# A change to a kernel

A Trainium2 kernel in raw Bass. Each change is traced through the code before it is run; then its result is given, and at the end why.

## The inputs

From the reference program:

~~~python
kernel_name = 'mk_vit_tower_postln_d2_tok_img1024_r4_d89858'
~~~

The reference program's inputs, by name, type and shape:

~~~text
x: float32 [16, 96, 96, 3]
L0_tok_W_proj: float32 [256, 768]
L0_tok_b_proj: float32 [256]
L0_tok_pos_emb: float32 [36, 256]
L0_attn_Wk: float32 [256, 256]
L0_attn_Wq: float32 [256, 256]
L0_attn_Wv: float32 [256, 256]
L0_attn_Wu: float32 [256, 256]
L0_attn_kln_w: float32 [16]
L0_attn_kln_b: float32 [16]
L0_attn_qln_w: float32 [16]
L0_attn_qln_b: float32 [16]
L0_ffn_cn_w1: float32 [256, 256]
L0_ffn_cn_b1: float32 [256]
L0_ffn_cn_w2: float32 [256, 128]
L0_ffn_cn_b2: float32 [128]
L0_ffn_cn_w3: float32 [128, 64]
L0_ffn_cn_b3: float32 [64]
L0_ffn_cn_w4: float32 [64, 1]
L0_ffn_cn_b4: float32 [1]
L0_ffn_gc_w1: float32 [256, 128]
L0_ffn_gc_b1: float32 [128]
L0_ffn_gc_w2: float32 [128, 64]
L0_ffn_gc_b2: float32 [64]
L0_ffn_gc_w3: float32 [64, 1]
L0_ffn_gc_b3: float32 [1]
L0_ffn_adaptive_range: float32 [1]
L1_attn_Wq: float32 [256, 256]
L1_attn_bq: float32 [256]
L1_attn_Wk: float32 [256, 256]
L1_attn_bk: float32 [256]
L1_attn_Wv: float32 [256, 256]
L1_attn_bv: float32 [256]
L1_attn_Wo: float32 [256, 256]
L1_attn_bo: float32 [256]
L1_ffn_Wr: float32 [256, 64]
L1_ffn_br: float32 [64]
L1_ffn_Wup: float32 [64, 256, 64]
L1_ffn_bup: float32 [64, 64]
L1_ffn_Wgate: float32 [64, 256, 64]
L1_ffn_bgate: float32 [64, 64]
L1_ffn_Wdown: float32 [64, 64, 256]
L1_ffn_bdown: float32 [64, 256]
~~~

## The kernel

This version passes the check below. Parts that the changes do not touch are left out, as marked.

~~~python
from contextlib import ExitStack
import numpy as np
import concourse.bass as bass
from concourse import mybir
F32 = mybir.dt.float32
F32R = mybir.dt.float32r
ALU = mybir.AluOpType
ACT = mybir.ActivationFunctionType
AX = mybir.AxisListType
P = 128
B, SEQ, E = 16, 36, 256
NT = B * SEQ
HALF = NT // 2
EC = E // P
# ... lines 15 to 20 left out
PAIRS = B // 2
# ... lines 22 to 32 left out
CYCLES = 3
# ... lines 34 to 74 left out
    half = HD // 2
# ... lines 76 to 87 left out
def build(nc, d, out):
    ctx = ExitStack()
    with ctx:
# ... lines 91 to 94 left out
        ps = ctx.enter_context(nc.psum_tensor("ps", [P, 8, 512], F32))
# ... lines 96 to 114 left out
        ha = sb("ha", [P, EC, NT])
        hb = sb("hb", [P, EC, NT])
        res = sb("res", [P, EC, NT])
        xc = sb("xc", [P, EC, NT])
# ... lines 119 to 132 left out
        sq = part(tmp, 0, EC, NT)
        sd = part(tmp, EC * NT, EC, NT)
        rs = part(tmp, 2 * EC * NT, EC, NT)
# ... lines 136 to 147 left out
        cx = sb("cx", [P, EC, NT])
# ... lines 149 to 153 left out
        gsum = sb("gsum", [P, EC, B])
        gg1 = sb("gg1", [P, B])
        gg2 = sb("gg2", [64, B])
        gth = sb("gth", [P, B])
        gco = sb("gco", [P, 2])
# ... lines 159 to 198 left out
        before = xc[:].rearrange("p c n -> p (c n)")[:, 0:2 * NT - NX]
# ... lines 200 to 208 left out
        def C(name, rows=P):
            a, n = CST[name]
            return cst[0:rows, a:a + n]
        def par_col(name, rows=P):
            return par[0:rows, PCOL[name]:PCOL[name] + 1]
# ... lines 214 to 220 left out
        s_ld_gc = sem("s_ld_gc")
# ... lines 222 to 254 left out
        s_s_read = sem("s_s_read")
        s_sub_ready = sem("s_sub_ready")
# ... lines 257 to 264 left out
        s_u_psum = sem("s_u_psum")
        s_r_ready = sem("s_r_ready")
        s_mean_psum = sem("s_mean_psum")
        s_xc_ready = sem("s_xc_ready")
        s_sqn_ready = sem("s_sqn_ready")
        s_var_psum = sem("s_var_psum")
        s_sdn_ready = sem("s_sdn_ready")
        s_x_ready = sem("s_x_ready")
        s_pool_ready = sem("s_pool_ready")
        s_gsum_ready = sem("s_gsum_ready")
        s_g1p = sem("s_g1p")
        s_g1r = sem("s_g1r")
        s_g2p = sem("s_g2p")
        s_g2r = sem("s_g2r")
        s_g3p = sem("s_g3p")
        s_g3r = sem("s_g3r")
        s_l1p = sem("s_l1p")
        s_l1r = sem("s_l1r")
# ... lines 283 to 288 left out
        s_f_ready = sem("s_f_ready")
# ... lines 290 to 333 left out
        def hs_(half):
            return slice(half * HALF, (half + 1) * HALF)
        def split(ap):
            return ap.rearrange("p (b t) -> p b t", t=SEQ)
        @block.sync
        def _(sp):
            sp.dma_start(cst[:], d["cst"]).then_inc(s_ld_cst, 16)
            sp.dma_start(par[:], d["par"]).then_inc(s_ld_par, 16)
            sp.dma_start(wa0[:, 0:2], d["wa0"][:, 0:2]).then_inc(s_ld_a0k, 16)
            for i in range(3):
                sp.dma_start(w_proj[:, 2 * i:2 * i + 2], d["w_proj"][:, 2 * i:2 * i + 2]).then_inc(s_ld_x[i], 16)
                sp.dma_start(patches[:, 2 * i:2 * i + 2], d["patches"][:, 2 * i:2 * i + 2]).then_inc(s_ld_x[i], 16)
            sp.dma_start(posb[:], d["pos"]).then_inc(s_ld_pos, 16)
            sp.dma_start(wa0[:, 2:4], d["wa0"][:, 2:4]).then_inc(s_ld_a0v, 16)
            sp.dma_start(cw[:], d["cw"]).then_inc(s_ld_cn, 16)
            sp.dma_start(gw[:], d["gw"]).then_inc(s_ld_gc, 16)
            sp.dma_start(wr[:], d["wr"]).then_inc(s_ld_wr, 16)
            sp.dma_start(br[:], d["br"]).then_inc(s_ld_wr, 16)
            sp.dma_start(bdown[:], d["bdown"]).then_inc(s_ld_misc, 16)
            sp.dma_start(bup[:], d["bup"]).then_inc(s_ld_misc, 16)
# ... lines 354 to 360 stand in the diff
                sp.dma_start(fs_dram[:, hs_(half)], fst[NX * half:NX * half + NX, :]).then_inc(s_fs_stored, 16)
            sp.wait_ge(s_fs_stored, 32)
            fs_rows = fs_dram.rearrange("(p j) n -> j p n", j=2)
            for f in range(XP // FP):
                if f >= FB:
                    sp.wait_ge(s_hw_ready, FP * (f - FB + 1))
                for j in range(2):
                    sp.dma_start(fb[XH * j:XH * j + XH, f % FB],
                                 fs_rows[j:j + 1, FP * f:FP * f + FP, :].to_broadcast([XH, FP, NT]))\
                      .then_inc(s_fb_ld[f % FB], 16)
            for i in range(TTN):
                sp.wait_ge(s_out_ready, i + 1)
                sp.dma_start(out[i * TT:(i + 1) * TT, :], ofin[:, i, :]).then_inc(s_stored, 16)
            sp.wait_ge(s_stored, 16 * TTN)
# ... lines 375 to 378 left out
        gw1 = gw[:, 0:2 * P].rearrange("p (c n) -> p c n", c=EC)
        gw2 = gw[:, 2 * P:2 * P + 64]
        gw3 = gw[0:64, 2 * P + 64:2 * P + 64 + P]
        def layer_in(layer):
            return ha if layer == 0 else hb
        def pass_io(cy):
            return [(hb, res), (res, xc), (xc, res)][cy]
        @block.tensor
        def _(pe):
            def proj(w, x, bank, half_first=True):
                for half in range(2):
                    for c in range(EC):
                        for k in range(EC):
                            ins = pe.matmul(ps[:, bank + 2 * c + half, 0:HALF], w[:, k, c * P:(c + 1) * P],
                                            x[:, k, hs_(half)], start=(k == 0), stop=(k == EC - 1))
                return ins
            pe.wait_ge(s_ld_cst, 16)
            pe.wait_ge(s_ld_a0k, 16)
            for m in range(2):
                for ci in range(EC):
                    for co_ in range(EC):
                        ins = pe.matmul(ps[:, 4 + m, ci * E + co_ * P:ci * E + co_ * P + P],
                                        wa0[:, m, co_, ci * P:(ci + 1) * P], C("center"), start=True, stop=True)
                ins.then_inc(s_w_psum, 1)
            for k in range(KD):
                if k % 2 == 0:
                    pe.wait_ge(s_ld_x[k // 2], 32)
                for half in range(2):
                    for c in range(EC):
# ... lines 408 to 426 stand in the diff
                def back(m):
                    pe.wait_ge(s_hrs_ready, m + 1)
                    for t in (0, 2, 1, 3):
                        if t == 1:
                            pe.wait_ge(s_back_first, 2 * m + 2)
                        for c in range(EC):
                            ins = pe.matmul(ps[:, 4 * m + 2 * (t // 2) + c, (t % 2) * QT:(t % 2 + 1) * QT],
                                            C("head_back")[32 * t:32 * t + 32, c * P:(c + 1) * P],
                                            hrs[32 * t:32 * t + 32, m], start=True, stop=True)
                        ins.then_inc(s_back_psum if t % 2 else s_back_first, 1)
                if layer == 0:
                    pe.wait_ge(s_w_ready, 2)
                    pe.wait_ge(s_h0_ready, 4)
                    proj(wkc[:, 0], x, 0).then_inc(s_kraw, 1)
                    proj(wkc[:, 1], x, 4).then_inc(s_qraw, 1)
                    for m, (psum, squares) in enumerate(((s_kvar, s_sq_k), (s_qvar, s_sq_q))):
                        pe.wait_ge(squares, 1)
                        pe.wait_ge(s_kcopy, m + 1)
                        buf = sq if m == 0 else sd
                        for t in range(4):
                            for c in range(EC):
                                ins = pe.matmul(ps[32 * t:32 * t + 32, 4 * m, 0:QT],
                                                C("head_rows")[:, 32 * c:32 * c + 32], buf[:, c, t * QT:(t + 1) * QT],
# ... lines 450 to 454 left out
                else:
                    pe.wait_ge(s_ld_a1, 16)
                    for half in range(2):
                        pe.wait_ge(s_x_ready, 3 + half)
# ... lines 459 to 466 left out
                def scores(n, i):
                    if i >= 2:
                        pe.wait_ge(s_s_read if layer == 0 else s_sub_ready, n - 1)
                    for j in range(2):
                        b = 2 * i + j
                        for c in range(EC):
                            ins = pe.matmul(ps[QP * j:QP * j + QP, 2 * (i % 2) + c, 0:HPC * SEQ],
                                            qt[:, c, b * SEQ:b * SEQ + QP], kb[:, c, :, b * SEQ:(b + 1) * SEQ],
                                            start=True, stop=True)
                    ins.then_inc(s_s_psum, 1)
                def values(n, i):
                    if i == 0:
                        pe.wait_ge(s_qhat_ready if layer == 0 else s_qb_ready, 2 + 2 * layer)
                    if n:
                        pe.wait_ge(s_vm_ready, n)
                    for j in range(2):
                        pe.wait_ge(s_xr_ready, 2 * n + j + 1)
                        for k in range(EC):
                            ins = pe.matmul(ps[0:TRI * SEQ, 6, j * E:(j + 1) * E], xr[:, j, k, :], w[:, 2, k, :],
                                            start=(k == 0), stop=(k == EC - 1))
                    ins.then_inc(s_v_psum, 1)
                def turn(i):
                    n = n0 + i
                    if n:
                        pe.wait_ge(s_turned, n + layer)
                    if i < PAIRS:
                        pe.wait_ge(s_p_ready, n + 1)
                        for t in range(NTRI):
                            ins = pe.transpose(ps[0:TRI * SEQ, 4 + t // 3, (t % 3) * P:(t % 3 + 1) * P],
# ... lines 496 to 501 left out
                def weigh(n):
                    pe.wait_ge(s_turned, n + layer + 1)
                    pe.wait_ge(s_vm_ready, n + 1)
                    if n:
                        pe.wait_ge(s_o_ready, n)
                    for j in range(2):
                        for t in range(NTRI):
                            a, b_ = TRI * HD * t, min(TRI * HD * (t + 1), E)
# ... lines 510 to 515 stand in the diff
                for i in range(PAIRS + 2):
                    if i == PAIRS // 2 - 1:
                        pe.wait_ge(s_q_ready, 2 * layer + 2)
                    if i == PAIRS // 2:
                        pe.wait_ge(s_kb2_ready, layer + 1)
                    if i < PAIRS:
                        scores(n0 + i, i)
                    if i >= 1:
# ... lines 524 to 546 stand in the diff
                    u = 2 * cy + half
                    if cy == 0:
# ... lines 549 to 565 stand in the diff
                      .then_inc(s_l3p, 1)
                for half in range(2):
# ... lines 568 to 576 stand in the diff
                    pe.wait_ge(s_sc_ready, 1)
                    for i in range(TTN // 2):
                        ins = pe.transpose(ps[:, 3, i * TT:(i + 1) * TT],
                                           sc[:, i, :, :].rearrange("p h e -> p (h e)"), ident[0:TT, 0:TT])
                    ins.then_inc(s_tr_psum, 1)
                elif step == "shift":
                    pe.wait_ge(s_srt_ready, 1)
                    pe.matmul(ps[0:NX, 2, 0:HALF], ident[:, NX:P], srt[:], start=True, stop=True).then_inc(s_sh_psum, 1)
                elif step == "sums":
                    pe.wait_ge(s_st_ready, 1)
                    pe.matmul(ps[:, 1, 0:2 * NG], both, st[:], start=True, stop=True).then_inc(s_st_psum, 1)
                elif step == "groups":
                    pe.wait_ge(s_dg_ready, 1)
                    for j, bank in enumerate((0, 2)):
                        pe.matmul(ps[:, bank, 0:HALF], C("ones", NX),
                                  dg[:].rearrange("p g e -> p (g e)")[:, hs_(j)], start=True, stop=True)\
                          .then_inc(s_g_psum, 1)
                elif step == "selected":
                    pe.wait_ge(s_d_ready, 2)
                    pe.matmul(ps[:, 1, 0:NG], C("same_expert"), sel[:], start=True, stop=True).then_inc(s_d_psum, 1)
                elif step == "counts":
                    pe.wait_ge(s_cnt_ready, nk)
                    pe.matmul(ps[0:NX, 2, 0:nk], C("same_expert")[:, 0:NX], cnt[:, 0:nk], start=True, stop=True)
                    pe.matmul(ps[NX:P, 2, 0:nk], C("same_expert")[:, NX:P], cnt[:, 0:nk], start=True, stop=False)
                    pe.matmul(ps[NX:P, 2, 0:nk], ident[0:NX, 0:NX], cnt[0:NX, nk:2 * nk], start=False, stop=True)\
                      .then_inc(s_cnt_psum, 1)
                elif step == "total":
                    pe.wait_ge(s_mk_ready, 1)
                    pe.matmul(ps[:, 3, 0:HALF], C("same_half"), msc[:], start=True, stop=True).then_inc(s_sum_psum, 1)
            pe.wait_ge(s_ld_wr, 32)
            pe.wait_ge(s_x_ready, 6)
            for i in range(TTN):
                for k in range(EC):
                    ins = pe.matmul(ps[0:TT, 3, i * NX:(i + 1) * NX], ha[:, k, i * TT:(i + 1) * TT], wr[:, k, :],
# ... lines 611 to 652 left out
            ins.then_inc(s_y_psum, 1)
            pe.wait_ge(s_y_ready, 1)
            for i in range(TTN):
                for c in range(EC):
                    ins = pe.transpose(ps[0:TT, 4 + i // 2, (i % 2) * E + c * P:(i % 2) * E + (c + 1) * P],
                                       res[:, c, i * TT:(i + 1) * TT], ident)
                if i % 2:
                    ins.then_inc(s_yt_psum, 1)
        @block.scalar
# ... lines 662 to 667 stand in the diff
                act.activation(wkc[:, m].rearrange("p c n -> p (c n)"), ps[:, 4 + m, :], ACT.Copy)\
                   .then_inc(s_w_ready, 1)
            def bank4(first, half=None):
# ... lines 671 to 684 stand in the diff
                        for c in range(EC):
                            if layer == 0:
                                ins = act.activation(kb[:, c, h, hs_(half)], kc[:, c, hs_(half)], ACT.Identity,
                                                     bias=scal[:, 1, h:h + 1], scale=scal[:, 0, h:h + 1])
                            else:
                                ins = act.activation(kb[:, c, h, hs_(half)], kc[:, c, hs_(half)], ACT.Copy,
                                                     scale=C("head_of")[:, h:h + 1])
                    return ins
                if layer == 0:
                    act.wait_ge(s_kcopy, 1)
                    act.activation(sq, kc[:], ACT.Square).then_inc(s_sq_k, 1)
                    act.wait_ge(s_kcopy, 2)
                    act.activation(sd, cx[:], ACT.Square).then_inc(s_sq_q, 1)
                    for m, psum in enumerate((s_kvar, s_qvar)):
                        act.wait_ge(psum, 1)
                        act.activation(hsd[:, m], ps[:, 4 * m, 0:QT], ACT.Sqrt, bias=C("eps")).then_inc(s_hsd_ready, 1)
# ... lines 701 to 703 left out
                    for half in range(2):
                        act.wait_ge(s_qhat_ready, half + 1)
                        act.activation(qt[:, :, hs_(half)], cx[:, :, hs_(half)], ACT.Identity, bias=par_col("qln_b"),
                                       scale=par_col("qln_w")).then_inc(s_q_ready, 1)
                else:
                    for half in range(2):
                        for m, (psum, bias, buf) in enumerate(((s_k1_psum, "bk", kc), (s_q1_psum, "bq", cx))):
                            act.wait_ge(psum, half + 1)
                            for c in range(EC):
                                ins = act.activation(buf[:, c, hs_(half)], ps[:, 4 * m + 2 * c + half, 0:HALF],
                                                     ACT.Identity, bias=par_col(bias + ("1" if c else "")))
# ... lines 715 to 717 left out
                n0 = PAIRS * layer
                def exps(n):
                    act.wait_ge(s_sub_ready, n + 1)
                    if n >= 2:
                        act.wait_ge(s_turn_psum, n - 1 + layer)
                        act.wait_ge(s_rs_done, n - 1)
                    act.activation(psb[:, n % 2, 0:HEADS, :], ssb[:, n % 2], ACT.Exp, scale=0.25)\
                       .then_inc(s_p_ready, 1)
                def keep_turned(i):
                    n = n0 + i
                    act.wait_ge(s_turn_psum, n + layer + 1)
                    if i < PAIRS:
                        if n >= 2:
                            act.wait_ge(s_o_psum, n - 1)
                        ins = act.activation(pt[:, n % 2].rearrange("p (a t) q -> p a (t q)", a=2),
                                             ps[0:TRI * SEQ, 4:6, 0:3 * P], ACT.Copy)
                    if i >= 1:
                        for c in range(EC):
                            dst = cx[:, c, 2 * (i - 1) * SEQ:2 * i * SEQ].rearrange("p (j t) -> p j t", j=2)
                            src = ps[:, 4 + c, 3 * P:4 * P].rearrange("p (j q) -> p j q", j=2)[:, :, 0:SEQ]
                            if layer == 0:
                                ins = act.activation(dst, src, ACT.Copy)
                            else:
                                ins = act.activation(dst, src, ACT.Identity, bias=par_col("bv1" if c else "bv"))
                    ins.then_inc(s_turned, 1)
                for i in range(PAIRS + 2):
                    if i >= 1:
                        keep_turned(i - 1)
                    if i < PAIRS:
                        exps(n0 + i)
                    if i == 0:
                        act.wait_ge(s_khat_ready, 2 * layer + 2)
                    if i < 3:
# ... lines 751 to 766 stand in the diff
                    for c in range(EC):
# ... lines 768 to 777 stand in the diff
                                   bias=par_col("cn_b3", 64)).then_inc(s_l3r, 1)
                for half in range(2):
# ... lines 780 to 788 stand in the diff
                if u >= WS:
                    if u - WS < WU:
                        act.wait_ge(s_ug_psum, u - WS + 1)
                    else:
                        act.wait_ge(s_y_psum, u - WS - WU + 1)
                w_ = w_in[:, u].rearrange("p c n -> p (c n)") if u < WU else wdown[:, u - WU]
                act.activation(w_parts[:, u % WS, 0], w_, ACT.Copy).then_inc(s_whi_ready, 1)
            act.wait_ge(s_ld_in, 16)
# ... lines 797 to 808 left out
            for u in range(WU):
# ... lines 810 to 818 left out
                if u % 2 == 0:
                    act.activation(uu[:, p % 2].rearrange("p (h n) -> p h n", h=2), ps[:, bank:bank + 2, 0:HALF],
                                   ACT.Silu, bias=bup[:, p:p + 1]).then_inc(s_ug_ready, 1)
                else:
                    act.activation(vv[:, p % 2].rearrange("p (h n) -> p h n", h=2), ps[:, bank:bank + 2, 0:HALF],
                                   ACT.Identity, bias=bgate[:, p:p + 1]).then_inc(s_ug_ready, 1)
            for p in range(XP):
                if p >= HEAD:
# ... lines 827 to 832 stand in the diff
        def _(pool):
            for j in range(2):
                pool.memset(psb[:, j, HEADS:NTRI * TRI, :], 0.0).then_inc(s_pool_n, 1)
            for layer in range(2):
                x = layer_in(layer)
                if layer == 0:
                    pool.wait_ge(s_h0_ready, 4)
                else:
                    pool.wait_ge(s_x_ready, 4)
                for i in range(PAIRS):
                    if layer and i == 1:
                        def blocks(x):
                            return x[:, :, hs_(1)].rearrange("p c (b t) -> p c b t", t=SEQ)
                        cosb = C("cos").unsqueeze(1).unsqueeze(1).to_broadcast([P, EC, B // 2, SEQ])
                        sinb = C("sin").unsqueeze(1).unsqueeze(1).to_broadcast([P, EC, B // 2, SEQ])
                        pool.wait_ge(s_qswap_ready, 1)
                        pool.tensor_tensor(blocks(ha), blocks(ha), sinb, ALU.mult).then_inc(s_rope_n, 1)
                        pool.tensor_tensor(blocks(cx), blocks(cx), cosb, ALU.mult).then_inc(s_rope_n, 1)
                        pool.wait_ge(s_rope_n, 2)
                        pool.tensor_tensor(qt[:, :, hs_(1)], cx[:, :, hs_(1)], ha[:, :, hs_(1)], ALU.add)\
                            .then_inc(s_q_ready, 1)
                    if layer or i:
                        pool.wait_ge(s_v_psum, PAIRS * layer + i)
                    for j in range(2):
                        b = 2 * i + j
                        rep = x[:, :, b * SEQ:(b + 1) * SEQ].unsqueeze(2).to_broadcast([P, EC, TRI, SEQ])
                        pool.tensor_copy(xr[:, j].rearrange("p k (r t) -> p k r t", r=TRI), rep).then_inc(s_xr_ready, 1)
            pool.wait_ge(s_ld_cst, 16)
            pool.wait_ge(s_x_ready, 6)
            pool.memset(sel[:], 0.0).then_inc(s_pool_n, 1)
            for i, (rows, first) in enumerate(((slice(0, NX), 0), (slice(NX, P), NG - NGH))):
# ... lines 864 to 866 left out
                pool.tensor_copy(before[rows, at:at + NX], C("before")[rows, :]).then_inc(s_pool_n, 1)
                pool.memset(before[rows, at + NX:2 * NT - NX], 0.0).then_inc(s_pool_n, 1)
            pool.wait_ge(s_pool_n, 9)
            def split_weights(u):
                pool.wait_ge(s_whi_ready, u + 1)
                w_ = w_in[:, u].rearrange("p c n -> p (c n)") if u < WU else wdown[:, u - WU]
                pool.tensor_tensor(w_parts[:, u % WS, 1], w_, w_parts[:, u % WS, 0].bitcast(F32), ALU.subtract)\
# ... lines 874 to 876 left out
            for u in range(WU):
                split_weights(u + AHEAD)
                if u % 2:
                    p = u // 2
                    pool.wait_ge(s_ug_ready, u + 1)
                    pool.tensor_tensor(hh[:, p], uu[:, p % 2], vv[:, p % 2], ALU.mult).then_inc(s_hh_ready, 1)
# ... lines 883 to 885 left out
        def _(v):
# ... lines 887 to 890 left out
            def chain(ins):
                mark(ins)
                v.wait_ge(s_dve_n, marked[0])
# ... lines 894 to 897 left out
            chain(v.tensor_scalar(gco[:, 0:1], par_col("cn_b4"), 0.5, None, ALU.mult))
            v.tensor_scalar(gco[:, 1:2], par_col("gc_b3"), 0.5, None, ALU.mult).then_inc(s_pool_ready, 1)
            for c in range(EC):
                mark(v.tensor_scalar(posb[:, c], posb[:, c], par_col("b_proj1" if c else "b_proj"), None, ALU.add))
            v.wait_ge(s_dve_n, marked[0])
            v.wait_ge(s_tok_psum, 1)
            for c in range(EC):
                for half in range(2):
                    v.tensor_tensor(split(ha[:, c, hs_(half)]), split(ps[:, 2 * c + half, 0:HALF]),
                                    posb[:, c].unsqueeze(1).to_broadcast([P, B // 2, SEQ]), ALU.add)\
# ... lines 908 to 928 stand in the diff
                        ins = v.tensor_scalar(scal[:, j], C("head_of"), par_col(col), None, ALU.mult)
                    ins.then_inc(s_scal_ready, 1)
                    v.wait_ge(s_kraw, 1)
                    for c in range(EC):
                        for half in range(2):
                            ins = v.tensor_copy(kc[:, c, hs_(half)], ps[:, 2 * c + half, 0:HALF])
                    ins.then_inc(s_kcopy, 1)
                    v.wait_ge(s_qraw, 1)
                    for c in range(EC):
                        for half in range(2):
                            ins = v.tensor_copy(cx[:, c, hs_(half)], ps[:, 4 + 2 * c + half, 0:HALF])
                    ins.then_inc(s_kcopy, 1)
                    v.wait_ge(s_kcopy, 2)
                    for m in range(2):
                        v.wait_ge(s_hsd_ready, m + 1)
                        v.reciprocal(hrs[:, m], hsd[:, m]).then_inc(s_hrs_ready, 1)
                    for m, (x_, done) in enumerate(((kc, s_khat_ready), (cx, s_qhat_ready))):
                        for half in range(2):
                            v.wait_ge(s_back_psum, 2 * m + half + 1)
                            v.tensor_tensor(x_[:, :, hs_(half)], x_[:, :, hs_(half)],
                                            ps[:, 4 * m + 2 * half:4 * m + 2 * half + 2, 0:HALF], ALU.mult).then_inc(done, 1)
                        if m == 0:
                            v.wait_ge(s_scal_ready, 1)
                            v.wait_ge(s_khat_ready, 1)
                            for h in range(DVE_HEADS):
                                for c in range(EC):
                                    ins = v.tensor_scalar(kb[:, c, h, hs_(0)], kc[:, c, hs_(0)], scal[:, 0, h:h + 1],
                                                          scal[:, 1, h:h + 1], ALU.mult, ALU.add)
                            ins.then_inc(s_kb_ready, 1)
                else:
                    cosb = C("cos").unsqueeze(1).unsqueeze(1).to_broadcast([P, EC, B // 2, SEQ])
                    sinb = C("sin").unsqueeze(1).unsqueeze(1).to_broadcast([P, EC, B // 2, SEQ])
                    def blocks(x, half):
                        return x[:, :, hs_(half)].rearrange("p c (b t) -> p c b t", t=SEQ)
                    for half in range(2):
                        v.wait_ge(s_qb_ready, 2 * half + 1)
                        mark(v.stream_shuffle(xc[:, :, hs_(half)], kc[:, :, hs_(half)], SHUFFLE))
                        v.wait_ge(s_qb_ready, 2 * half + 2)
                        shuffled = v.stream_shuffle(ha[:, :, hs_(half)], cx[:, :, hs_(half)], SHUFFLE)
# ... lines 968 to 984 left out
                        if half == 0:
# ... lines 986 to 989 left out
                            for h in range(DVE_HEADS):
                                for c in range(EC):
                                    ins = v.tensor_scalar(kb[:, c, h, hs_(0)], kc[:, c, hs_(0)],
                                                          C("head_of")[:, h:h + 1], None, ALU.mult)
                            ins.then_inc(s_kb_ready, 1)
                n0 = PAIRS * layer
                def spread(a):
                    return a.unsqueeze(2).to_broadcast([P, HEADS, SEQ])
                def keep_values(n):
# ... lines 999 to 1001 left out
                    v.tensor_tensor(vm[:, n % 2], ps[0:TRI * SEQ, 6, :].rearrange("p (j e) -> p j e", j=2),
                                    C("v_mask", TRI * SEQ).unsqueeze(1).to_broadcast([TRI * SEQ, 2, E]), ALU.mult)\
                     .then_inc(s_vm_ready, 1)
                def shift(n, i):
                    a = n % 2
                    pss = ps[:, 2 * a:2 * a + 2, 0:HPC * SEQ].rearrange("p c (h t) -> p c h t", t=SEQ)
# ... lines 1008 to 1011 left out
                    if layer == 0:
                        causal = C("causal").unsqueeze(1).unsqueeze(1).to_broadcast([P, EC, HPC, SEQ])
                        v.tensor_tensor(sh, pss, causal, ALU.add).then_inc(s_s_read, 1)
                        v.wait_ge(s_s_read, n + 1)
                        chain(v.tensor_reduce(mx[:, a], ssb[:, a], AX.X, ALU.max))
                        v.tensor_tensor(ssb[:, a], ssb[:, a], spread(mx[:, a]), ALU.subtract).then_inc(s_sub_ready, 1)
                    else:
                        mv = mx[:, a].rearrange("p (c h) -> p c h", c=EC)
                        chain(v.tensor_reduce(mv, pss, AX.X, ALU.max))
                        v.tensor_tensor(sh, pss, mv.unsqueeze(3).to_broadcast([P, EC, HPC, SEQ]), ALU.subtract)\
                         .then_inc(s_sub_ready, 1)
                def sums(n):
                    a = n % 2
                    v.wait_ge(s_p_ready, n + 1)
                    v.tensor_reduce(sm[:, a], psb[:, a, 0:HEADS, :], AX.X, ALU.add).then_inc(s_rs_done, 1)
                    v.wait_ge(s_rs_done, n + 1)
                    chain(v.reciprocal(rc[:, a], sm[:, a]))
                def keep_weighed(n):
                    a = n % 2
                    v.wait_ge(s_o_psum, n + 1)
                    if n >= 2:
                        v.wait_ge(s_turn_psum, n + layer)
                    v.tensor_tensor(osb[:, a].rearrange("p (h d) -> p h d", d=HD),
# ... lines 1035 to 1040 stand in the diff
                    if i >= 1:
# ... lines 1042 to 1063 stand in the diff
            ins.then_inc(s_gsum_ready, 1)
            v.wait_ge(s_g3r, 1)
            chain(v.tensor_scalar(cg[:], gth[:], par_col("ar"), 0.7, ALU.mult, ALU.mult))
            mark(v.tensor_scalar(cg[:], cg[:], 0.1, None, ALU.add))
            chain(v.tensor_scalar(scal[:, 0, 0:1], par_col("ar"), 0.3, None, ALU.mult))
            for cy in range(CYCLES):
                xin, xout = pass_io(cy)
                for half in range(2):
                    u = 2 * cy + half
                    t_ = hs_(half)
                    v.wait_ge(s_th_ready, u + 1)
                    if cy > 0:
                        v.wait_ge(s_f_ready, u - 1)
                    cgb = cg[:, half * B // 2:(half + 1) * B // 2].unsqueeze(2).to_broadcast([P, B // 2, SEQ])
                    chain(v.scalar_tensor_tensor(split(co[:, t_]), split(th[:, t_]), scal[:, 0, 0:1], cgb,
                                                 ALU.mult, ALU.add))
                    mark(v.scalar_tensor_tensor(g1[:, 0, t_], xin[:, 1, t_], C("sign"), co[:, t_], ALU.mult, ALU.mult))
# ... lines 1081 to 1093 stand in the diff
            v.wait_ge(s_ld_wr, 32)
            chain(v.tensor_tensor(lg[:], ps[0:TT, 3, 0:TTN * NX].rearrange("p (i e) -> p i e", e=NX),
                                  br[:].unsqueeze(1).to_broadcast([TT, TTN, NX]), ALU.add))
            chain(v.tensor_reduce(lm[:], lg[:], AX.X, ALU.max))
            v.tensor_tensor(lg[:], lg[:], lm[:].unsqueeze(2).to_broadcast([TT, TTN, NX]), ALU.subtract)\
             .then_inc(s_lg_sub, 1)
            v.wait_ge(s_lg_exp, 1)
            chain(v.tensor_reduce(ls[:].rearrange("p (i h) -> p i h", h=2), sc[:], AX.X, ALU.add))
            chain(v.reciprocal(lr[:], ls[:]))
            flat = sc[:].rearrange("p i h e -> p (i h) e")
            v.tensor_tensor(flat, flat, lr[:].unsqueeze(2).to_broadcast([TT, TTN, NX]), ALU.mult)\
# ... lines 1105 to 1124 left out
            chain(v.tensor_tensor(srt[:, 0:near], srt[:, 0:near], srt[:, far:HALF], ALU.min))
            src, dst = srt, alt
            for m in (128, 64, 32, 16, 8, 4, 2, 1):
                n = far if m >= near else HALF
                a = src[:, 0:n].rearrange("p (n two m) -> p n two m", two=2, m=m)
                b_ = dst[:, 0:n].rearrange("p (n two m) -> p n two m", two=2, m=m)
# ... lines 1131 to 1138 left out
                src, dst = dst, src
# ... lines 1140 to 1148 left out
            src, dst = ma, mb
            for m in (256, 128, 64):
# ... lines 1151 to 1154 left out
                src, dst = dst, src
# ... lines 1156 to 1160 left out
            v.tensor_tensor(dg[:], ident[0:NX, 0:NX].unsqueeze(1).to_broadcast([NX, NG, NX]),
                            st[:, 0:NG].unsqueeze(2).to_broadcast([NX, NG, NX]), ALU.mult).then_inc(s_dg_ready, 1)
# ... lines 1163 to 1170 left out
            for g in range(NGH):
                v.tensor_scalar(junk[:].rearrange("p (j n) -> p j n", j=2), gall, st3[:, g:g + 1], None,
                                ALU.is_gt, ALU.add, accum_out=rank[:, g:g + 1]).then_inc(s_rank_ready, 1)
# ... lines 1174 to 1215 left out
            v.tensor_tensor(msc[:], mask[:], se[:], ALU.mult).then_inc(s_mk_ready, 1)
# ... lines 1217 to 1220 left out
            v.tensor_tensor(fst[:], msc[:], rden[:], ALU.mult).then_inc(s_fs_ready, 1)
            for p in range(XP + LAG):
                if p < XP:
# ... lines 1224 to 1227 left out
                    v.tensor_tensor(hw[p % 3], hh[:, p], fb[:, p // FP % FB, p % FP], ALU.mult).then_inc(s_hw_ready, 1)
# ... lines 1229 to 1242 left out
            v.wait_ge(s_sdn_ready, 7)
            chain(v.reciprocal(rsf[:], sdf[:]))
            for i in range(TTN):
                v.tensor_scalar(ofin[:, i], ps[0:TT, 4 + i // 2, (i % 2) * E:(i % 2 + 1) * E], ag[:, i, 0:1],
                                rsf[:, i:i + 1], ALU.subtract, ALU.mult).then_inc(s_out_ready, 1)
def _layout(a):
# ... lines 1249 to 1251 left out
    cols = {
# ... lines 1253 to 1256 left out
        "gc_b2": a["L0_ffn_gc_b2"], "gc_b3": np.tile(a["L0_ffn_gc_b3"], P), "ar": np.tile(a["L0_ffn_adaptive_range"], P),
# ... lines 1258 to 1296 left out
~~~

## The check

Each version is built for the chip and then run in the instruction-level simulator with its race detector on. The run must end, and the outputs must be finite and agree with the reference within bounds. A version can fail by a data race, a semaphore race, a deadlock, NaN or inf, wrong values, a read of memory that it has not written, or a refusal by the build. The simulator fills memory that was never written with NaN and refuses most reads of bytes that still belong to an earlier tile. The race detector takes semaphore waits and drains, with what follows from them, as order. Queue order serves between TensorE's matmuls and transposes, except in the row-tile case below; on another engine it does not order a compute instruction's write after an earlier compute instruction's read, whatever the distance. It also counts as data races, when nothing orders them, two engines on one PSUM bank and 32-partition quadrant, reads included; two matmuls from different row tiles of one tiling mode into one bank and quadrant; and two Pool instructions in which different Q7 cores both read or both write the same 16 partitions, the cores being counted from each operand's start partition. A wait on an engine's compute instruction covers its earlier compute instructions. Most reads of SBUF or PSUM bytes last written under another tensor's name are refused, padding included.

## Change 1, to the kernel above

~~~diff
--- before.py
+++ after.py
@@ -354,7 +354,7 @@
             sp.dma_start(bgate[:], d["bgate"]).then_inc(s_ld_misc, 16)
             sp.dma_start(into[:, 4 * EC * E:], d["w_in"]).then_inc(s_ld_in, 16)
             sp.dma_start(wdown[:], d["wdown"]).then_inc(s_ld_down, 16)
-            sp.wait_ge(s_u_psum, 1)
+            sp.wait_ge(s_u_psum, 2)
             sp.dma_start(wa1[:], d["wa1"]).then_inc(s_ld_a1, 16)
             sp.wait_ge(s_fs_ready, 1)
             for half in range(2):
@@ -408,19 +408,18 @@
                         ins = pe.matmul(ps[:, 2 * c + half, 0:HALF], w_proj[:, k, c * P:(c + 1) * P],
                                         patches[:, k, hs_(half)], start=(k == 0), stop=(k == KD - 1))
             ins.then_inc(s_tok_psum, 1)
-            def norm_stats(n):
-                for half in range(2):
-                    pe.wait_ge(s_r_ready, 2 * n + half + 1)
-                    for c in range(EC):
-                        ins = pe.matmul(ps[:, 4 + half, 0:HALF], C("all_mean"), res[:, c, hs_(half)],
-                                        start=(c == 0), stop=(c == EC - 1))
-                    ins.then_inc(s_mean_psum, 1)
-                for half in range(2):
-                    pe.wait_ge(s_sqn_ready, 2 * n + half + 1)
-                    for c in range(EC):
-                        ins = pe.matmul(ps[:, 6 + half, 0:HALF], C("all_mean"), sq[:, c, hs_(half)],
-                                        start=(c == 0), stop=(c == EC - 1))
-                    ins.then_inc(s_var_psum, 1)
+            def mean(n, half):
+                pe.wait_ge(s_r_ready, 2 * n + half + 1)
+                for c in range(EC):
+                    ins = pe.matmul(ps[:, 6 + half, 0:HALF], C("all_mean"), res[:, c, hs_(half)],
+                                    start=(c == 0), stop=(c == EC - 1))
+                ins.then_inc(s_mean_psum, 1)
+            def variance(n, half):
+                pe.wait_ge(s_sqn_ready, 2 * n + half + 1)
+                for c in range(EC):
+                    ins = pe.matmul(ps[:, 2 * half, 0:HALF], C("all_mean"), sq[:, c, hs_(half)],
+                                    start=(c == 0), stop=(c == EC - 1))
+                ins.then_inc(s_var_psum, 1)
             def attention(layer):
                 x = layer_in(layer)
                 w = wa0 if layer == 0 else wa1
@@ -510,6 +509,12 @@
                             ins = pe.matmul(ps[QP * j:QP * j + QP, 7, a:b_], pt[:, n % 2, t, QP * j:QP * j + QP],
                                             vm[:, n % 2, j, a:b_], start=True, stop=True)
                     ins.then_inc(s_o_psum, 1)
+                def project_out(half):
+                    for c in range(EC):
+                        for k in range(EC):
+                            ins = pe.matmul(ps[:, 2 * half + c, 0:HALF], w[:, 3, k, c * P:(c + 1) * P],
+                                            cx[:, k, hs_(half)], start=(k == 0), stop=(k == EC - 1))
+                    ins.then_inc(s_u_psum, 1)
                 n0 = PAIRS * layer
                 pe.wait_ge(s_kb_ready, 2 * layer + 2)
                 pe.wait_ge(s_q_ready, 2 * layer + 1)
@@ -524,23 +529,35 @@
                         turn(i - 1)
                     if i < PAIRS:
                         values(n0 + i, i)
+                    if i == PAIRS:
+                        pe.wait_ge(s_s_read if layer == 0 else s_sub_ready, n0 + PAIRS - 1)
+                        project_out(0)
                     if 1 <= i <= PAIRS:
                         weigh(n0 + i - 1)
+                    if i == PAIRS:
+                        mean(2 * layer, 0)
                 pe.wait_ge(s_turned, (PAIRS + 1) * (layer + 1))
-                proj(w[:, 3], cx, 0).then_inc(s_u_psum, 1)
+                project_out(1)
+                variance(2 * layer, 0)
+                mean(2 * layer, 1)
+                variance(2 * layer, 1)
             attention(0)
-            norm_stats(0)
-            pe.wait_ge(s_ld_gc, 16)
-            pe.wait_ge(s_gsum_ready, 1)
-            for k in range(EC):
-                ins = pe.matmul(ps[:, 3, 320:320 + B], gw1[:, k, :], gsum[:, k, :], start=(k == 0), stop=(k == EC - 1))
-            ins.then_inc(s_g1p, 1)
-            pe.wait_ge(s_g1r, 1)
-            pe.matmul(ps[0:64, 3, 336:336 + B], gw2, gg1[:], start=True, stop=True).then_inc(s_g2p, 1)
-            pe.wait_ge(s_g2r, 1)
-            pe.matmul(ps[:, 3, 352:352 + B], gw3, gg2[:], start=True, stop=True).then_inc(s_g3p, 1)
+            def global_net(layer):
+                if layer == 1:
+                    pe.wait_ge(s_ld_gc, 16)
+                    pe.wait_ge(s_gsum_ready, 1)
+                    pe.wait_ge(s_l1r, 1)
+                    for k in range(EC):
+                        ins = pe.matmul(ps[:, 1, 320:320 + B], gw1[:, k, :], gsum[:, k, :],
+                                        start=(k == 0), stop=(k == EC - 1))
+                    ins.then_inc(s_g1p, 1)
+                elif layer == 2:
+                    pe.wait_ge(s_g1r, 1)
+                    pe.matmul(ps[0:64, 1, 336:336 + B], gw2, gg1[:], start=True, stop=True).then_inc(s_g2p, 1)
+                else:
+                    pe.wait_ge(s_g2r, 1)
+                    pe.matmul(ps[:, 1, 352:352 + B], gw3, gg2[:], start=True, stop=True).then_inc(s_g3p, 1)
             pe.wait_ge(s_ld_cn, 16)
-            pe.wait_ge(s_g3r, 1)
             for cy in range(CYCLES):
                 xin, _ = pass_io(cy)
                 for half in range(2):
@@ -549,17 +566,22 @@
                         pe.wait_ge(s_x_ready, half + 1)
                     else:
                         pe.wait_ge(s_f_ready, u - 1)
+                        pe.wait_ge(s_g3r, 1)
                     for c in range(EC):
                         for k in range(EC):
                             ins = pe.matmul(ps[:, 4 * half + c, 0:HALF], cw1[:, k, c * P:(c + 1) * P],
                                             xin[:, k, hs_(half)], start=(k == 0), stop=(k == EC - 1))
                     ins.then_inc(s_l1p, 1)
+                if cy == 0:
+                    global_net(1)
                 for half in range(2):
                     pe.wait_ge(s_l1r, 2 * cy + half + 1)
                     for k in range(EC):
                         ins = pe.matmul(ps[:, 4 * half + 2, 0:HALF], cw2[:, k, :], g1[:, k, hs_(half)],
                                         start=(k == 0), stop=(k == EC - 1))
                     ins.then_inc(s_l2p, 1)
+                    if cy == 0:
+                        global_net(2 + half)
                 for half in range(2):
                     pe.wait_ge(s_l2r, 2 * cy + half + 1)
                     pe.matmul(ps[0:64, 4 * half + 3, 0:HALF], cw3, g2[:, hs_(half)], start=True, stop=True)\
@@ -568,9 +590,11 @@
                     pe.wait_ge(s_l3r, 2 * cy + half + 1)
                     pe.matmul(ps[:, 4 * half, 0:HALF], cw4, g3[:, hs_(half)], start=True, stop=True)\
                       .then_inc(s_l4p, 1)
-            norm_stats(1)
+            for half in range(2):
+                mean(1, half)
+            for half in range(2):
+                variance(1, half)
             attention(1)
-            norm_stats(2)
             both = C("same_expert", NX)
             def route(step):
                 if step == "scores":
@@ -662,6 +686,7 @@
         def _(act):
             act.wait_ge(s_ld_par, 16)
             act.wait_ge(s_ld_cst, 16)
+            act.preload_act_table(ACT.Sqrt)
             act.memzero(qt[:, :, NT:NT + QP]).then_inc(s_act_n, 1)
             for m in range(2):
                 act.wait_ge(s_w_psum, m + 1)
@@ -671,14 +696,13 @@
                 return ps[:, first:first + 4, 0:HALF].rearrange("p (c h) n -> p c h n", c=EC)
             def halves(x):
                 return x[:, :, 0:NT].rearrange("p c (h n) -> p c h n", h=2)
-            def norm(n):
-                for half in range(2):
-                    act.wait_ge(s_xc_ready, 2 * n + half + 1)
-                    act.activation(sq[:, :, hs_(half)], xc[:, :, hs_(half)], ACT.Square).then_inc(s_sqn_ready, 1)
-                for half in range(2):
-                    act.wait_ge(s_var_psum, 2 * n + half + 1)
-                    act.activation(sd[:, 0, hs_(half)], ps[:, 6 + half, 0:HALF], ACT.Sqrt, bias=C("eps"))\
-                       .then_inc(s_sdn_ready, 1)
+            def square(n, half):
+                act.wait_ge(s_xc_ready, 2 * n + half + 1)
+                act.activation(sq[:, :, hs_(half)], xc[:, :, hs_(half)], ACT.Square).then_inc(s_sqn_ready, 1)
+            def deviation(n, half):
+                act.wait_ge(s_var_psum, 2 * n + half + 1)
+                act.activation(sd[:, 0, hs_(half)], ps[:, 2 * half, 0:HALF], ACT.Sqrt, bias=C("eps"))\
+                   .then_inc(s_sdn_ready, 1)
             def attention(layer):
                 def spread_keys(half, first, last):
                     for h in range(first, last):
@@ -751,16 +775,25 @@
                         ins = spread_keys(1, 3 * i, min(3 * i + 3, HPC))
                         if i == 2:
                             ins.then_inc(s_kb2_ready, 1)
+                act.preload_act_table(ACT.Sqrt)
+                for half in range(2):
+                    square(2 * layer, half)
+                    deviation(2 * layer, half)
             attention(0)
-            norm(0)
-            act.wait_ge(s_g1p, 1)
-            act.activation(gg1[:], ps[:, 3, 320:320 + B], ACT.Gelu, bias=par_col("gc_b1"), scale=1.0 / SEQ)\
-               .then_inc(s_g1r, 1)
-            act.wait_ge(s_g2p, 1)
-            act.activation(gg2[:], ps[0:64, 3, 336:336 + B], ACT.Gelu, bias=par_col("gc_b2", 64)).then_inc(s_g2r, 1)
-            act.wait_ge(s_g3p, 1)
-            act.wait_ge(s_pool_ready, 1)
-            act.activation(gth[:], ps[:, 3, 352:352 + B], ACT.Tanh, bias=gco[:, 1:2], scale=0.5).then_inc(s_g3r, 1)
+            def global_net(layer):
+                if layer == 1:
+                    act.wait_ge(s_g1p, 1)
+                    act.activation(gg1[:], ps[:, 1, 320:320 + B], ACT.Gelu, bias=par_col("gc_b1"), scale=1.0 / SEQ)\
+                       .then_inc(s_g1r, 1)
+                elif layer == 2:
+                    act.wait_ge(s_g2p, 1)
+                    act.activation(gg2[:], ps[0:64, 1, 336:336 + B], ACT.Gelu, bias=par_col("gc_b2", 64))\
+                       .then_inc(s_g2r, 1)
+                else:
+                    act.wait_ge(s_g3p, 1)
+                    act.wait_ge(s_pool_ready, 1)
+                    act.activation(gth[:], ps[:, 1, 352:352 + B], ACT.Tanh, bias=gco[:, 1:2], scale=0.5)\
+                       .then_inc(s_g3r, 1)
             for cy in range(CYCLES):
                 for half in range(2):
                     act.wait_ge(s_l1p, 2 * cy + half + 1)
@@ -768,10 +801,14 @@
                         ins = act.activation(g1[:, c, hs_(half)], ps[:, 4 * half + c, 0:HALF], ACT.Gelu,
                                              bias=par_col("cn_b11" if c else "cn_b1"))
                     ins.then_inc(s_l1r, 1)
+                if cy == 0:
+                    global_net(1)
                 for half in range(2):
                     act.wait_ge(s_l2p, 2 * cy + half + 1)
                     act.activation(g2[:, hs_(half)], ps[:, 4 * half + 2, 0:HALF], ACT.Gelu, bias=par_col("cn_b2"))\
                        .then_inc(s_l2r, 1)
+                    if cy == 0:
+                        global_net(2 + half)
                 for half in range(2):
                     act.wait_ge(s_l3p, 2 * cy + half + 1)
                     act.activation(g3[:, hs_(half)], ps[0:64, 4 * half + 3, 0:HALF], ACT.Gelu,
@@ -780,9 +817,12 @@
                     act.wait_ge(s_l4p, 2 * cy + half + 1)
                     act.activation(th[:, hs_(half)], ps[:, 4 * half, 0:HALF], ACT.Tanh, bias=gco[:, 0:1], scale=0.5)\
                        .then_inc(s_th_ready, 1)
-            norm(1)
+            act.preload_act_table(ACT.Sqrt)
+            for half in range(2):
+                square(1, half)
+            for half in range(2):
+                deviation(1, half)
             attention(1)
-            norm(2)
             act.wait_ge(s_x_ready, 6)
             act.activation(x_hi, ha[:], ACT.Copy).then_inc(s_xhi_ready, 1)
             def split_weights(u):
@@ -827,6 +867,7 @@
                     split_hidden(p)
                 if AHEAD <= p + 1 < XP:
                     split_weights(WU + p + 1)
+            act.preload_act_table(ACT.Sqrt)
             act.wait_ge(s_ag_ready, TTN)
             act.activation(sdf[:], ag[:, :, 1], ACT.Sqrt, bias=C("eps", TT)).then_inc(s_sdn_ready, 1)
         @block.gpsimd
@@ -908,21 +949,19 @@
                      .then_inc(s_h0_ready, 1)
             def halves(x):
                 return x[:, :, 0:NT].rearrange("p c (h n) -> p c h n", h=2)
-            def norm(n, dst):
-                for half in range(2):
-                    v.wait_ge(s_mean_psum, 2 * n + half + 1)
-                    v.wait_ge(s_r_ready, 2 * n + half + 1)
-                    v.tensor_tensor(xc[:, :, hs_(half)], res[:, :, hs_(half)],
-                                    ps[:, 4 + half, 0:HALF].unsqueeze(1).to_broadcast([P, EC, HALF]), ALU.subtract)\
-                     .then_inc(s_xc_ready, 1)
-                for half in range(2):
-                    v.wait_ge(s_sdn_ready, 2 * n + half + 1)
-                    chain(v.reciprocal(rs[:, 0, hs_(half)], sd[:, 0, hs_(half)]))
-                    if half == 0:
-                        v.wait_ge(s_xc_ready, 2 * n + 2)
-                    v.tensor_tensor(dst[:, :, hs_(half)], xc[:, :, hs_(half)],
-                                    rs[:, 0, hs_(half)].unsqueeze(1).to_broadcast([P, EC, HALF]), ALU.mult)\
-                     .then_inc(s_x_ready, 1)
+            def center(n, half):
+                v.wait_ge(s_mean_psum, 2 * n + half + 1)
+                v.wait_ge(s_r_ready, 2 * n + half + 1)
+                v.tensor_tensor(xc[:, :, hs_(half)], res[:, :, hs_(half)],
+                                ps[:, 6 + half, 0:HALF].unsqueeze(1).to_broadcast([P, EC, HALF]), ALU.subtract)\
+                 .then_inc(s_xc_ready, 1)
+            def rescale(n, half, dst):
+                v.wait_ge(s_sdn_ready, 2 * n + half + 1)
+                chain(v.reciprocal(rs[:, 0, hs_(half)], sd[:, 0, hs_(half)]))
+                v.wait_ge(s_xc_ready, 2 * n + half + 1)
+                v.tensor_tensor(dst[:, :, hs_(half)], xc[:, :, hs_(half)],
+                                rs[:, 0, hs_(half)].unsqueeze(1).to_broadcast([P, EC, HALF]), ALU.mult)\
+                 .then_inc(s_x_ready, 1)
             def attention(layer):
                 if layer == 0:
                     for j, col in enumerate(("kln_w", "kln_b")):
@@ -1035,6 +1074,18 @@
                                     ps[:, 7, 0:E].rearrange("p (h d) -> p h d", d=HD),
                                     rc[:, a].unsqueeze(2).to_broadcast([P, HEADS, HD]), ALU.mult)\
                      .then_inc(s_o_ready, 1)
+                def residual(half):
+                    x = layer_in(layer)
+                    v.wait_ge(s_u_psum, 2 * layer + half + 1)
+                    for c in range(EC):
+                        if layer == 0:
+                            ins = v.tensor_tensor(res[:, c, hs_(half)], ps[:, 2 * half + c, 0:HALF], x[:, c, hs_(half)],
+                                                  ALU.add)
+                        else:
+                            ins = v.scalar_tensor_tensor(res[:, c, hs_(half)], ps[:, 2 * half + c, 0:HALF],
+                                                         par_col("bo1" if c else "bo"), x[:, c, hs_(half)],
+                                                         ALU.add, ALU.add)
+                    ins.then_inc(s_r_ready, 1)
                 for i in range(PAIRS + 1):
                     if i < PAIRS:
                         shift(n0 + i, i)
@@ -1042,22 +1093,16 @@
                         sums(n0 + i - 1)
                     if i < PAIRS:
                         keep_values(n0 + i)
+                    if i == PAIRS:
+                        residual(0)
                     if i >= 1:
                         keep_weighed(n0 + i - 1)
-                v.wait_ge(s_u_psum, layer + 1)
-                x = layer_in(layer)
-                for half in range(2):
-                    for c in range(EC):
-                        if layer == 0:
-                            ins = v.tensor_tensor(res[:, c, hs_(half)], ps[:, 2 * c + half, 0:HALF], x[:, c, hs_(half)],
-                                                  ALU.add)
-                        else:
-                            ins = v.scalar_tensor_tensor(res[:, c, hs_(half)], ps[:, 2 * c + half, 0:HALF],
-                                                         par_col("bo1" if c else "bo"), x[:, c, hs_(half)],
-                                                         ALU.add, ALU.add)
-                    ins.then_inc(s_r_ready, 1)
+                center(2 * layer, 0)
+                residual(1)
+                center(2 * layer, 1)
+                for half in range(2):
+                    rescale(2 * layer, half, hb if layer == 0 else ha)
             attention(0)
-            norm(0, hb)
             v.wait_ge(s_x_ready, 2)
             for c in range(EC):
                 ins = v.tensor_reduce(gsum[:, c], split(hb[:, c, :]), AX.X, ALU.add)
@@ -1081,13 +1126,14 @@
                     chain(v.scalar_tensor_tensor(g1[:, 1, t_], xin[:, 0, t_], C("minus_sign"), co[:, t_], ALU.mult, ALU.mult))
                     ins = v.tensor_tensor(xout[:, :, t_], xin[:, :, t_], g1[:, :, t_], ALU.add)
                     ins.then_inc(s_f_ready, 1)
+                    if cy == CYCLES - 1:
+                        v.wait_ge(s_f_ready, u + 1)
+                        v.tensor_tensor(res[:, :, t_], res[:, :, t_], hb[:, :, t_], ALU.add).then_inc(s_r_ready, 1)
             for half in range(2):
-                v.wait_ge(s_f_ready, 2 * CYCLES - 1 + half)
-                v.tensor_tensor(res[:, :, hs_(half)], res[:, :, hs_(half)], hb[:, :, hs_(half)], ALU.add)\
-                 .then_inc(s_r_ready, 1)
-            norm(1, hb)
+                center(1, half)
+            for half in range(2):
+                rescale(1, half, hb)
             attention(1)
-            norm(2, ha)
             v.wait_ge(s_xhi_ready, 1)
             v.tensor_tensor(x_lo, ha[:], x_hi.bitcast(F32), ALU.subtract).then_inc(s_xlo_ready, 1)
             v.wait_ge(s_lg_psum, 1)
~~~

### Trace

**Step 1. Hunks in order.**
- sync: the `wa1` load waits `s_u_psum` 2 instead of 1.
- PE: `norm_stats` is split into `mean` (banks 6, 7 instead of 4, 5) and `variance` (banks 0, 2 instead of 6, 7).
- PE: `project_out(half)` writes banks 2*half+c and increments `s_u_psum` per half.
- PE: at i == 8 come `project_out(0)`, `weigh`, `mean(…,0)`. After the loop come `project_out(1)`, variance 0, mean 1, variance 1.
- PE: the global net moves from bank 3 to bank 1 and into cycle 0. The `s_g3r` wait moves to cy > 0.
- PE: for n=1, the means and then the variances run before `attention(1)`.
- ACT: `square`/`deviation` per half, `preload_act_table(ACT.Sqrt)` in four places, and the global net interleaved.
- DVE: `center`, `rescale` and `residual` per half. The `res + hb` add moves into the last cycle.

**Step 2. `project_out(0)` over the score banks.** `scores(6)` used banks 0,1 and `scores(7)` banks 2,3. The wait is `s_s_read` >= 7 in layer 0 and `s_sub_ready` >= 15 in layer 1, so shift of pair 6 has finished reading banks 0,1. Its input `cx` columns 0:288 are pairs 0..3. `turn(7)` has waited `s_turned` 7 (8 in layer 1), which covers pair 5 and below. Closed. `project_out(1)` writes banks 2,3 after `s_turned` 9 or 18, which follows the last `exps`, which waited `s_sub_ready` 8 or 16.

**Step 3. Counts.** `s_u_psum` reaches 1,2 in layer 0 and 3,4 in layer 1; `residual` waits 2*layer+half+1. `s_r_ready` is 1,2, then 3,4 from the last cycle, then 5,6; `mean(n, half)` waits 2n+half+1. These match. The `wa1` load waits 2, so both halves of the layer 0 projection have read their weights.

**Step 4. Could the interleaving deadlock?** At i=8 PE runs `turn(7)`, `project_out(0)`, `weigh(7)` and `mean(0,0)`. DVE runs `sums(7)`, `residual(0)` (needs `s_u_psum` 1), `keep_weighed(7)` (needs `weigh(7)`) and `center(0,0)` (needs the mean). PE then runs `turn(8)`, which needs at most `keep_weighed(7)`, and `project_out(1)`. ACT finishes `keep_turned(8)` before `square(0,0)`. Then `variance(0,0)`, `residual(1)`, `mean(0,1)`, `center(0,1)` and `variance(0,1)` follow. No cycle appears.

**Step 5. Banks at the end of attention.** Mean half 0 writes bank 6, last read by `keep_values(7)`, which precedes `residual(0)` on DVE, and `s_r_ready` covers it. Mean half 1 writes bank 7 after `residual(1)`, hence after `keep_weighed(7)`. Variance half 0 writes bank 0 after `center`, which follows `residual(0)`. Variance half 1 writes bank 2 after `residual(1)` has read banks 2,3. All four are ordered.

**Step 6. Cycle 0.** L1 half 0 waits `s_x_ready` 1 and writes banks 0,1. Bank 0 was read by `deviation(0,0)`, which the rescale waited on. Bank 2 is untouched until L2, after `s_x_ready` 2. Half 1 takes banks 4,5, last read before `s_turned` 9. `global_net(1)` writes bank 1 columns 320:336 after `s_l1r` 1, so ACT has left that bank. The second and third matmuls wait `s_g1r` and `s_g2r`. Cycle 1 overwrites bank 1 only after `s_g3r` 1. PE and ACT issue L2 half 0, net 2, L2 half 1, net 3 in one mutual order, so nothing stalls there. DVE raises `s_gsum_ready` before it waits `s_g3r`.

**Step 7. Norm 1 going in.** `res + hb` waits `s_f_ready` 5 and 6, as the removed code did. Mean half 0 writes bank 6, which ACT last read for L2 half 1. The `s_th_ready` 5 that led to `s_r_ready` 3 comes later on ACT, so it covers that read. Bank 7 was read for L3 half 1, before `s_th_ready` 6. Banks 0 and 2 are free by then. `rescale(1, half, hb)` follows the `hb` reads through `center`'s `s_r_ready` wait.

**Step 8. Norm 1 going out.** Who next writes banks 0 and 2? PE order is `variance(1,0)` to bank 0, `variance(1,1)` to bank 2, then `attention(1)`: `pe.wait_ge(s_ld_a1, 16)` and, per half, `pe.wait_ge(s_x_ready, 3 + half)`. The matmuls themselves are left out, but ACT reads their results from `ps[:, 4 * m + 2 * c + half, 0:HALF]` after `s_k1_psum`/`s_q1_psum` of half+1. For half 0 these are banks 0,2 (K) and 4,6 (Q). So PE writes bank 2 once `s_x_ready` is 3.

What does `s_x_ready` 3 imply? It comes from `rescale(1, 0, hb)`, which waits `s_sdn_ready` >= 3. That is `deviation(1,0)`, the read of bank 0. The read of bank 2 is `deviation(1,1)`: `ps[:, 2 * half, 0:HALF]` with half = 1. It is the next ACT instruction and raises `s_sdn_ready` to 4. Only `rescale(1,1)` waits for 4, and it gives `s_x_ready` 4.

**Step 9. Does another line order them?** `s_xc_ready` 4 precedes the deviation. `s_var_psum` 4 runs from PE to ACT, the wrong direction. `s_ld_a1` depends on `s_u_psum` 2, from layer 0. Queue order does not relate ACT to PE. In the old layout variance half 1 was in bank 7 and mean half 1 in bank 5, both odd, while half 0's projections use even banks; no extra wait was needed then. Lines 459-466 are left out; the printed lines show no wait on `s_sdn_ready` 4 before the half 0 write. Both accesses cover all partitions and columns 0:288, so this is a same-byte conflict as well as a bank conflict. The Trainium skill's PSUM page warns that a TensorE write and a ScalarE read on one bank and quadrant collide without arbitration and must be guarded by semaphore.

**Step 10. Remaining places.** Norm 2 is followed by PE waiting `s_x_ready` 6, which covers `s_sdn_ready` 6; closed. `sd` and `rs` are rewritten only after earlier consumers have been waited on. `preload_act_table` names a function the kernel already uses; the Trainium skill does not say how the builder treats the call, so nothing is rested on it. Possible aliases of `xc` in lines left out stay undecided.

**Step 11. Weighing.** Counts, deadlock order and the global net hold. One conflict stands: `deviation(1,1)` reads bank 2 while layer 1's half 0 K projection may overwrite it, with only `s_x_ready` 3 in front. DVE's reciprocal and multiply make a real overlap unlikely in time, but a detector that accepts only waits and drains, with what follows from them, as order between two engines should report it. The forecast is a data race.

Verdict before the run: it fails with a data race (chance of passing: 10 in 100).

### Result

The version failed with a data race.

~~~text
PsumBankConflict: PSUM bank conflict (core 0): PE WRITE(ps) and the earlier Activation READ(ps) both use PSUM bank 2, partitions 0-31, and nothing orders them: the earlier instruction is Activation instruction #104 and engine PE is only synchronized with Activation instructions through #103.
Prior Instruction I-2727 : ACT Activation wait:S[s_var_psum]>=4 out=[dt.float32@tmp_set+1440:[[4224, 128], [1, 288]]] in=[dt.float32@ps_set+1024:[[4096, 128], [1, 288]], dt.float32@cst_set+1390:[[1527, 128], [1, 1]], 1, 0] func=ActivationFunctionType.Sqrt  update:S[s_sdn_ready]++1
Current Instruction I-665 :  PE Matmult out=[dt.float32@ps_set+1024:[[4096, 128], [1, 288]]] in=[dt.float32@hb_set:[[1152, 128], [1, 288]], dt.float32@into_set+640:[[18432, 128], [1, 128]]] start_tensor_calc=True stop_tensor_calc=False tile_size=(128, 128) tile_position=(0, 0) 
~~~

## Trying a fix

Steps 8 and 9 found it: Activation #104 is `deviation(1, 1)`, reading bank 2 after `s_var_psum` 4; PE's I-665 overwrites that bank, synchronized only through #103. A PE wait for `s_sdn_ready` 4 before layer 1's projections supplies the order and keeps the new banks.

~~~diff
--- before.py
+++ after.py
@@ -454,4 +454,5 @@
                 else:
                     pe.wait_ge(s_ld_a1, 16)
+                    pe.wait_ge(s_sdn_ready, 4)
                     for half in range(2):
                         pe.wait_ge(s_x_ready, 3 + half)
~~~

Norms 0 and 1 raise `s_sdn_ready` to exactly 4, the fourth by the conflicting read. Both variances precede `attention(1)` on PE, so the wait needs nothing later and should not deadlock. Increment 5 depends on later PE work, so it is ordered after the wait. The remaining risk is a second race in layer 1 or after it, perhaps through buffers that share memory in left-out lines. Chance of passing: 85 in 100.

The patched version passed the check.

The pass confirms that the added wait orders the read before layer 1's projections and that the check finds no second fault; the patched version was not run on a chip. The patch cures the fault. It orders more than the conflict needs: half 0's projections into banks 0, 4 and 6, where nothing was in conflict, now also wait for `deviation(1, 1)`. A wait before only the bank 2 matmul would need lines that are left out.

## Why change 1 failed

The rule is in the Trainium skill's PSUM page: two engines on one bank and quadrant need a semaphore between them. Before the change, variance half 1 stood in bank 7. Layer 1's projections write that bank only for half 1, after `s_x_ready` 4, and `weigh` writes it later still. Should the accesses overlap on a chip, the collision raises an error and corrupts the read.

The trace in hindsight. The forecast of a data race was right. Step 8 decided it by comparing `s_x_ready` 3 with `s_sdn_ready` 4, and step 9 ruled out the other orders; the message confirms both, including the same columns 0:288.

Step 2 is false in one number: "`turn(7)` has waited `s_turned` 7 (8 in layer 1)". In layer 1, n is 15 and the wait is n + layer = 16. With 9 increments from layer 0, that still covers pair 5, so the conclusion stands.

Step 8 inferred the matmuls' banks from the ACT reads, since lines 459 to 466 are left out; the message confirms bank 2 for half 0. Step 4 rested partly on left-out lines of `turn`. The patched version's pass shows that the remaining counts and the `preload_act_table` calls satisfy the check.

To carry over. When a per-half PSUM scratch result moves to another bank, find the next phase's first writer of that bank and check that the waits in front of it imply the scratch's last read in that bank. A wait for half 0 does not by itself cover the read of half 1; it does only where that read comes before what the wait counts, as with bank 6 in step 7.
